# A change to a kernel

A Trainium2 kernel in Tile for eight cores. Each change is traced through the code before it is run; then its result is given, and at the end why.

## The inputs

From the reference program:

~~~python
kernel_name = 'mk_xattn_ffn_d1_seqx_r4_db638b'
~~~

The reference program's inputs, by name, type and shape, before any split over the cores:

~~~text
x: bfloat16 [16, 256, 256]
ctx_1024: bfloat16 [16, 256, 256]
L0_xattn_igate_kernel: bfloat16 [768, 8]
L0_xattn_igate_bias: bfloat16 [8]
L0_xattn_fgate_kernel: bfloat16 [768, 8]
L0_xattn_fgate_bias: bfloat16 [8]
L0_xattn_outnorm_weight: bfloat16 [8, 32]
L0_ffn_w12: bfloat16 [8, 1024, 256]
L0_ffn_w3: bfloat16 [8, 256, 512]
L0_ffn_gate_w: bfloat16 [8, 256]
~~~

## The kernel

This version passes the check below. Parts that the changes do not touch are left out, as marked.

~~~python
import math
from contextlib import ExitStack
import concourse.bass as bass
import concourse.tile as tile
from concourse import mybir
from concourse.libnrt import PhysicalAddress, get_dma_mask_from_physical, logical_to_physical_core_id
BF = mybir.dt.bfloat16
F32 = mybir.dt.float32
U32 = mybir.dt.uint32
I32 = mybir.dt.int32
ALU = mybir.AluOpType
ACT = mybir.ActivationFunctionType
AX = mybir.AxisListType
ENG = mybir.EngineType
GROUPS = [list(range(8))]
MESH = ("core_a", "core_b", "hbm")
C = 64
# ... lines 18 to 24 left out
def kernel(tc, ins, outs):
    nc = tc.nc
    V, S, G, T = nc.vector, nc.scalar, nc.gpsimd, nc.tensor
# ... lines 28 to 31 left out
    with (
        tc.sbuf_pool(name="const", bufs=1) as cp,
        tc.sbuf_pool(name="work", bufs=2) as wp,
        tc.psum_pool(name="psA", bufs=2) as psA,
        tc.psum_pool(name="psB", bufs=2) as psB,
        tc.psum_pool(name="psH", bufs=1) as psH,
        tc.psum_pool(name="psM", bufs=1) as psM,
        ExitStack() as stack,
    ):
        x_sb = cp.tile([128, 4, 256], BF, name="x_sb")
        c_sb = cp.tile([128, 4, 256], BF, name="c_sb")
        wraw = cp.tile([128, 2, 6, 8], BF, name="wraw")
        w12_sb = cp.tile([128, 8, 256], BF, name="w12_sb")
        w3_sb = cp.tile([128, 2, 512], BF, name="w3_sb")
        braw = cp.tile([48, 1], BF, name="braw")
        ow_sb = cp.tile([128, 256], BF, name="ow_sb")
        gw_sb = cp.tile([8, 256], BF, name="gw_sb")
        nc.sync.dma_start(out=x_sb[:], in_=x[:, :, :].rearrange("b (s p) d -> p (b s) d", p=128))
        nc.scalar.dma_start(out=c_sb[:], in_=ctx[:, :, :].rearrange("b (s p) d -> p (b s) d", p=128))
        nc.sync.dma_start(out=wraw[:, 0], in_=ins[pre + "fgate_kernel"][:, :].rearrange("(k p) n -> p k n", p=128))
        nc.sync.dma_start(out=wraw[:, 1], in_=ins[pre + "igate_kernel"][:, :].rearrange("(k p) n -> p k n", p=128))
        G.memset(braw[:], 0.0)
        for b in range(2):
            for r0, nm in ((0, "fgate_bias"), (32, "igate_bias")):
                nc.scalar.dma_start(
                    out=braw[r0 + 8 * b : r0 + 8 * b + 8, 0:1], in_=ins[pre + nm][:].rearrange("(n o) -> n o", o=1)
                )
        nc.sync.dma_start(out=w12_sb[:], in_=ins["L0_ffn_w12"][0, :, :].rearrange("(j p) d -> p j d", p=128))
        nc.sync.dma_start(out=w3_sb[:], in_=ins["L0_ffn_w3"][0, :, :].rearrange("(j p) d -> p j d", p=128))
        nc.sync.dma_start(out=gw_sb[:], in_=ins["L0_ffn_gate_w"][:, :])
        nc.sync.dma_start(
            out=ow_sb[:], in_=ins[pre + "outnorm_weight"][:, :].rearrange("h d -> (h d)").partition_broadcast(128)
        )
        S.preload_act_table_set("natural_log_exp_and_others")
        dif = cp.tile([128, 128], F32, name="dif")
        iotaC = cp.tile([128, C], BF, name="iotaC")
        iota8 = cp.tile([128, 2, 8], F32, name="iota8")
        d16 = cp.tile([128, 16], F32, name="d16")
        ident = cp.tile([128, 128], BF, name="ident")
        identf = cp.tile([128, 128], F32, name="identf")
        neg = cp.tile([128, 4, 128], BF, name="neg")
        tri = cp.tile([128, 128], BF, name="tri")
        cen = cp.tile([128, 128], BF, name="cen")
        sel16 = cp.tile([48, 16], F32, name="sel16")
        sel = cp.tile([48, 16, 128], BF, name="sel")
        m2 = cp.tile([48, 256], BF, name="m2")
        wz = cp.tile([128, 2, 6, 48], BF, name="wz")
        bias = cp.tile([48, 1], F32, name="bias")
        v1 = cp.tile([128, 4, 8, 33], BF, name="v1")
        cTm = [cp.tile([128, 4, 2, 256], BF, name=f"cTm{b}") for b in range(2)]
        sb_ = [cp.tile([128, 2, 4, 33], BF, name=f"sb{b}") for b in range(2)]
        G.iota(dif[:], [[1, 128]], base=0, channel_multiplier=-1, allow_small_or_imprecise_dtypes=True)
        G.iota(d16[:], [[1, 16]], base=0, channel_multiplier=-1, allow_small_or_imprecise_dtypes=True)
        G.memset(wz[:], 0.0)
        G.memset(cen[:], 0.0)
        for k in range(4):
            G.memset(cen[32 * k : 32 * k + 32, 32 * k : 32 * k + 32], -1.0 / 32.0)
        G.memset(v1[:, :, :, 32:33], 1.0)
        for b in range(2):
            for g in range(2):
                c0 = 32 * g + 8 * b
                G.tensor_copy(wz[:, b, :, c0 : c0 + 8], wraw[:, g])
        G.memset(m2[:], 0.0)
        st6 = cp.tile([128, 4, 6], F32, name="st6")
        mv = cp.tile([128, 4, 2], F32, name="mv")
        lnv = cp.tile([128, 4], F32, name="lnv")
        rs = cp.tile([128, 4], F32, name="rs")
        q_sb = cp.tile([128, 4, 256], BF, name="q_sb")
        cT = [cp.tile([128, 2, 256], BF, name=f"cT{b}") for b in range(2)]
        qT = [cp.tile([128, 2, 256], BF, name=f"qT{b}") for b in range(2)]
        wT = [cp.tile([128, 1024], BF, name=f"wT{k}") for k in range(3)]
        wall = [cp.tile([128, 8, 1024], BF, name=f"wall{k}") for k in range(3)]
        af = cp.tile([16, 256], F32, name="af")
        mf = cp.tile([16, 256], F32, name="mf")
        ef = cp.tile([16, 256], F32, name="ef")
        lf = cp.tile([16, 256], F32, name="lf")
        cs = cp.tile([16, 256], F32, name="cs")
        av = cp.tile([16, 256], F32, name="av")
        mm = cp.tile([16, 256], F32, name="mm")
        rr = cp.tile([16, 4, 128], F32, name="rr")
        aT = cp.tile([128, 2, 16], F32, name="aT")
        wf = cp.tile([128, 4, 16], F32, name="wf")
        def transp(ps, src, b):
            for dt in range(2):
                for st in range(2):
                    T.transpose(ps[:, dt, 128 * st : 128 * st + 128], src[:, 2 * b + st, 128 * dt : 128 * dt + 128], ident[:])
        def masked_keys(b):
            for k in range(4):
                G.tensor_copy(cTm[b][32 * k : 32 * k + 32, k], cT[b][32 * k : 32 * k + 32])
        with tc.manual_schedule(engines={ENG.DVE, ENG.PE, ENG.Activation}):
            V.tensor_scalar(ident[:], dif[:], 0.0, None, ALU.is_equal)
            V.memset(cTm[0][:], 0.0)
            V.tensor_tensor(cen[:], cen[:], ident[:], ALU.add)
            for i in range(4):
                V.bn_stats(st6[:, i], x_sb[:, i])
            for i in range(4):
                V.bn_aggr(mv[:, i], st6[:, i])
            S.activation(lnv[:], mv[:, :, 1], ACT.Ln, bias=1e-5)
            S.activation(rs[:], lnv[:], ACT.Exp, scale=-0.5)
            V.tensor_scalar(identf[:], dif[:], 0.0, None, ALU.is_equal)
            V.tensor_scalar(sel16[:], d16[0:48], 0.0, None, ALU.is_equal)
            V.scalar_tensor_tensor(sel16[:], d16[0:48], -32.0, sel16[:], ALU.is_equal, ALU.add)
            pc = [psA.tile([128, 2, 256], BF, name="pm") for _ in range(2)]
            for b in range(2):
                transp(pc[b], c_sb, b)
            for b in range(2):
                S.copy(cT[b][:], pc[b][:])
            for i in range(4):
                V.tensor_scalar(q_sb[:, i], x_sb[:, i], mv[:, i, 0:1], rs[:, i : i + 1], ALU.subtract, ALU.mult)
            gp = psM.tile([48, 256], F32, name="yp")
            n = 0
            for b in range(2):
# ... lines 144 to 154 stand in the diff
            pq_ = [psB.tile([128, 2, 256], BF, name="pq") for _ in range(2)]
            for b in range(2):
                transp(pq_[b], q_sb, b)
            V.tensor_scalar(sel[:], sel16[:].unsqueeze(2).to_broadcast([48, 16, 128]), -1.0, None, ALU.mult)
            S.copy(qT[0][:], pq_[0][:])
            V.tensor_copy(qT[1][:], pq_[1][:])
            pw = psM.tile([128, 1024], BF, name="rt")
            for j in range(8):
                T.transpose(pw[:, 128 * j : 128 * j + 128], w12_sb[:, j, 0:128], ident[:])
            for b in range(2):
                for k in range(2):
                    T.matmul(gp[:], wz[:, b, k], qT[b][:, k], start=False, stop=(n == 11))
                    n += 1
            V.tensor_copy(bias[:], braw[:])
            V.tensor_copy(wT[0][:], pw[:])
            S.activation(af[:], gp[0:16], ACT.Abs, bias=bias[0:16])
            V.tensor_scalar(mf[:], gp[0:16], bias[0:16], 0.0, ALU.add, ALU.min)
            S.activation(ef[:], af[:], ACT.Exp, scale=-1.0)
            S.activation(lf[:], ef[:], ACT.Ln, bias=1.0)
            pw1 = psM.tile([128, 1024], BF, name="rt")
            for j in range(8):
                T.transpose(pw1[:, 128 * j : 128 * j + 128], w12_sb[:, j, 128:256], ident[:])
            V.tensor_copy(wT[1][:], pw1[:])
            V.tensor_tensor_scan(cs[:], mf[:], lf[:], 0.0, ALU.add, ALU.subtract)
# ... lines 179 to 185 stand in the diff
                    T.transpose(pw2[:, 256 * ht + 128 * j : 256 * ht + 128 * j + 128], w3_sb[:, j, 128 * ht : 128 * ht + 128], ident[:])
            S.copy(wT[2][:], pw2[:])
            V.tensor_copy(m2[0:16], mm[:])
            V.tensor_tensor(m2[32:48], mm[:], m2[0:16], ALU.subtract)
            M0 = mm[:, 127:128]
            V.tensor_scalar(rr[:, 0], av[:, 0:128], M0, HL, ALU.subtract, ALU.subtract)
            V.tensor_scalar(rr[:, 1], mm[:, 128:256], -1.0, M0, ALU.mult, ALU.add)
            V.scalar_tensor_tensor(rr[:, 2:4].rearrange("p a c -> p (a c)"), mm[:], -1.0, cs[:], ALU.mult, ALU.subtract)
            tps = psM.tile([128, 6, 16], F32, name="yp")
            for st in range(2):
                T.transpose(tps[:, st], av[:, 128 * st : 128 * st + 128], identf[0:16, 0:16])
            for st in range(4):
                T.transpose(tps[:, 2 + st], rr[:, st], identf[0:16, 0:16])
            V.tensor_scalar(aT[:], tps[:, 0:2], -HL, None, ALU.add)
            S.activation(wf[:], tps[:, 2:6], ACT.Exp)
            V.tensor_scalar(wf[:, 2:4], wf[:, 2:4], 4e12, None, ALU.min)
        for k in range(4):
            G.tensor_scalar(neg[:, k], dif[:], 0.0, -1e30, ALU.is_lt, ALU.mult)
        masked_keys(0)
        G.memset(cTm[1][:], 0.0)
        o_sb = [cp.tile([128, 2, 256], BF, name=f"o_sb{b}") for b in range(2)]
        oall = [cp.tile([128, 8, 512], BF, name=f"oall{b}") for b in range(2)]
        cc = stack.enter_context(
            tc.collective(replica_groups=GROUPS, shared_outs=[w[:] for w in wall] + [o[:] for o in oall], sems=5)
        )
        for k in range(3):
            inc = cc.remote_dma_broadcast_einops(wall[k][:], wT[k][:], remote_sem=cc.sems[k], repeat="R p f -> S p R f")
            cc.wait_inc(cc.sems[k], inc, acquire=[wall[k][:]])
        masked_keys(1)
        for b in range(2):
            G.memset(sb_[b][:], 0.0)
        G.tensor_scalar(tri[:], dif[:], 0.0, None, ALU.is_gt)
        G.iota(iotaC[:], [[1, C]], base=-256, channel_multiplier=0, allow_small_or_imprecise_dtypes=True)
        G.iota(iota8[:, 0], [[1, 8]], base=0, channel_multiplier=0, allow_small_or_imprecise_dtypes=True)
        G.iota(
            iota8[:, 1].rearrange("p (a j) -> p a j", j=2), [[2, 4], [-1, 2]], base=1, channel_multiplier=0,
            allow_small_or_imprecise_dtypes=True,
        )
        x1 = cp.tile([128, 4, 256], F32, name="x1")
        xln = cp.tile([128, 4, 256], BF, name="xln")
        gwT = cp.tile([128, 2, 8], F32, name="gwT")
        Gb = [cp.tile([128, 2, 8, C], BF, name=f"Gb{b}") for b in range(2)]
        Gw = [cp.tile([128, 2, 8, C], BF, name=f"Gw{b}") for b in range(2)]
        GT = [cp.tile([128, 2, 4, 128], BF, name=f"GT{b}") for b in range(2)]
        def rsqrt_dve(name, v, shape):
            y = wp.tile(shape, F32, name=name + "y")
            t = wp.tile(shape, F32, name=name + "t")
            yi = y[:].bitcast(I32)
            V.tensor_scalar(yi, v[:].bitcast(I32), 1, None, ALU.logical_shift_right)
            V.tensor_scalar(yi, yi, -1.0, float(0x5F3759DF), ALU.mult, ALU.add)
            for _ in range(3):
                V.tensor_tensor(t[:], y[:], y[:], ALU.mult)
# ... lines 238 to 460 stand in the diff
            for arm in tc.SwitchCoreId([ENG.Pool], n=256):
                rank = arm.logical % 8
                first = arm.logical - rank
                dst = phys(first, arm)
                pa = PhysicalAddress.from_phys(dst)
                cc.remote_dma(
                    oall[b][:, rank], o_sb[b][:].rearrange("p i d -> p (i d)"),
                    remote_sem=cc.sems[3 + b], pid=pa.pnc, routing_id=pa.rid,
                    dma_engine_mask=get_dma_mask_from_physical(arm.pa.phys, dst),
                )
                if rank == 0:
                    inc = sum(bin(get_dma_mask_from_physical(phys(first + r, arm), dst)).count("1") for r in range(8))
                    cc.wait_inc(cc.sems[3 + b], inc, acquire=[oall[b][:]])
            ov = out[:, :, :].rearrange("(r b) (s p) d -> p r b s d", b=2, p=128)
# ... lines 475 to 487 stand in the diff
~~~

## The check

Each version is built for the chip and then run in the instruction-level simulator with its race detector on. The run must end, and the outputs must be finite and agree with the reference within bounds. A version can fail by a data race, a semaphore race, a deadlock, NaN or inf, wrong values, a read of memory that it has not written, or a refusal by the build. The simulator fills memory that was never written with NaN and refuses most reads of bytes that still belong to an earlier tile. Tile gives a tile its slot at its first write; tiles of one tag take their slots in the order in which the code first writes them, while other ready work may be reordered; a deadlock over slots is found when the kernel is built.

## Change 1, to the kernel above

~~~diff
--- before.py
+++ after.py
@@ -144,11 +144,11 @@
                 for k in range(2, 6):
                     T.matmul(gp[:], wz[:, b, k], cT[b][:, k % 2], start=(n == 0), stop=False)
                     n += 1
-            vp = psH.tile([128, 4, 256], F32, name="H")
+            vp = [psH.tile([128, 2, 256], F32, name=f"H{k}") for k in range(2)]
             for i in range(4):
                 for dt in range(2):
                     T.matmul(
-                        vp[:, i, 128 * dt : 128 * dt + 128],
+                        vp[i // 2][:, i % 2, 128 * dt : 128 * dt + 128],
                         cT[i // 2][:, dt, 128 * (i % 2) : 128 * (i % 2) + 128],
                         cen[:], start=True, stop=True,
                     )
@@ -179,7 +179,7 @@
             V.scalar_tensor_tensor(av[:], gp[32:48], bias[32:48], cs[:], ALU.add, ALU.subtract)
             V.tensor_tensor_scan(mm[:], av[:], av[:], -3.0e38, ALU.max, ALU.max)
             for j in range(2):
-                S.copy(v1[:, 2 * j : 2 * j + 2, :, 0:32], vp[:, 2 * j : 2 * j + 2].rearrange("p i (h d) -> p i h d", h=8))
+                S.copy(v1[:, 2 * j : 2 * j + 2, :, 0:32], vp[j][:].rearrange("p i (h d) -> p i h d", h=8))
             pw2 = psM.tile([128, 1024], BF, name="rt")
             for ht in range(4):
                 for j in range(2):
@@ -238,223 +238,233 @@
                 V.scalar_tensor_tensor(t[:], t[:], -0.5, v[:], ALU.mult, ALU.mult)
                 V.scalar_tensor_tensor(y[:], t[:], 1.5, y[:], ALU.add, ALU.mult)
             return y
-        def state(b):
-            v1s = wp.tile([128, 8, 33], BF, name="v1s")
-            V.tensor_tensor(v1s[:], v1[:, 2 * b], wf[:, 0, 8 * b : 8 * b + 8].unsqueeze(2).to_broadcast([128, 8, 33]), ALU.mult)
-            sp = psM.tile([128, 2, 4, 33], F32, name="yp")
-            for dt in range(2):
-                T.matmul(sp[:, dt], c_sb[:, 2 * b, 128 * dt : 128 * dt + 128], v1s[:, 4 * dt : 4 * dt + 4], start=True, stop=True)
-            for k in range(4):
-                r = slice(32 * k, 32 * k + 32)
-                if k % 2:
-                    S.copy(sb_[b][r, :, k], sp[r, :, k])
-                else:
-                    V.tensor_copy(sb_[b][r, :, k], sp[r, :, k])
-            hp = psM.tile([128, 8, 33], F32, name="yp")
-            for dt in range(2):
-                T.matmul(hp[:, 4 * dt : 4 * dt + 4], qT[b][:, dt, 128:256], sb_[b][:, dt], start=True, stop=True)
-            hs = wp.tile([128, 8, 33], BF, name="hs")
-            V.tensor_tensor(hs[:], hp[:], wf[:, 1, 8 * b : 8 * b + 8].unsqueeze(2).to_broadcast([128, 8, 33]), ALU.mult)
-            return hs
-        def attention(b):
-            H = psH.tile([128, 2, 8, 64], F32, name="H")
-            hs = None
-            for p in range(4):
-                pm = psA.tile([128, 2, 256], F32, name="pm")
-                pq = psB.tile([128, 2, 256], F32, name="pq")
-                D = wp.tile([128, 2, 256], BF, name="D")
-                Cm = wp.tile([128, 2, 256], BF, name="Cm")
-                for j in range(2):
-                    T.matmul(pm[:, j], sel[:, 8 * b + 2 * p + j], m2[:], start=(j == 0), stop=False, skip_group_check=True)
-                T.matmul(pm[:].rearrange("p j c -> p (j c)"), ident[:], neg[:], start=False, stop=True, skip_group_check=True)
-                for j in range(2):
-                    h = 2 * p + j
-                    for t in range(2):
-                        sl = slice(128 * t, 128 * t + 128)
-                        T.matmul(pq[:, j, sl], cTm[b][:, h % 4, h // 4, sl], qT[b][:, h // 4, sl], start=True, stop=True)
-                for t in range(2):
-                    for j in range(2):
-                        bh = 8 * b + 2 * p + j
-                        sl = slice(128 * t, 128 * t + 128)
-                        S.activation(D[:, j, sl], pm[:, j, sl], ACT.Exp, bias=aT[:, t, bh : bh + 1])
+        class Batch:
+            def __init__(self, b):
+                self.b = b
+                self.Cm, self.H = {}, {}
+            def A(self, g):
+                b, t, k = self.b, g // 2, g % 2
+                sl = slice(128 * t, 128 * t + 128)
+                pm = psA.tile([128, 4, 128], F32, name="pm")
+                pq = psB.tile([128, 4, 128], F32, name="pq")
+                D = wp.tile([128, 4, 128], BF, name="D")
+                Cm = self.Cm[g] = wp.tile([128, 4, 128], BF, name="Cm")
+                for j in range(4):
+                    T.matmul(pm[:, j], sel[:, 8 * b + 4 * k + j], m2[:, sl], start=(j == 0), stop=False, skip_group_check=True)
+                T.matmul(pm[:], ident[:], neg[:], start=False, stop=True, skip_group_check=True)
+                for j in range(4):
+                    T.matmul(pq[:, j], cTm[b][:, j, k, sl], qT[b][:, k, sl], start=True, stop=True)
+                for j in range(4):
+                    bh = 8 * b + 4 * k + j
+                    S.activation(D[:, j], pm[:, j], ACT.Exp, bias=aT[:, t, bh : bh + 1])
                 V.tensor_tensor(Cm[:], D[:], pq[:], ALU.mult)
-                for t in range(2):
-                    for j in range(2):
-                        h = 2 * p + j
-                        T.matmul(
-                            H[:, t, h, 0:33], Cm[:, j, 128 * t : 128 * t + 128], v1[:, 2 * b + t, h],
-                            start=(h == 0), stop=(t == 0), skip_group_check=True,
-                        )
-                if p == 0:
-                    hs = state(b)
-            T.matmul(H[:, 1, :, 0:33], ident[:], hs[:], start=False, stop=True, skip_group_check=True)
-            n = wp.tile([128, 2, 8], F32, name="n")
-            ssq = wp.tile([128, 2, 8], F32, name="ssq")
-            hw = wp.tile([128, 2, 8, 32], F32, name="hw")
-            sq = wp.tile([128, 2, 8, 32], F32, name="sq")
-            S.activation(sq[:], H[:, :, :, 0:32], ACT.Square)
-            V.scalar_tensor_tensor(n[:], H[:, :, :, 32], -1.0, wf[:, 2:4, 8 * b : 8 * b + 8], ALU.mult, ALU.max)
-            V.tensor_tensor(n[:], n[:], H[:, :, :, 32], ALU.max)
-            V.tensor_scalar(n[:], n[:], 1e-6, 1e-3, ALU.add, ALU.mult)
-            V.tensor_tensor(n[:], n[:], n[:], ALU.mult)
-            V.tensor_reduce(ssq[:], sq[:], AX.X, ALU.add)
-            vr = wp.tile([128, 2, 8], F32, name="vr")
-            V.scalar_tensor_tensor(vr[:], ssq[:], 1.0 / 32.0, n[:], ALU.mult, ALU.add)
-            V.tensor_tensor(
-                hw[:], H[:, :, :, 0:32],
-                ow_sb[:].rearrange("p (h d) -> p h d", h=8).unsqueeze(1).to_broadcast([128, 2, 8, 32]), ALU.mult,
-            )
-            lv = wp.tile([128, 2, 8], F32, name="lv")
-            rh = wp.tile([128, 2, 8], F32, name="rh")
-            S.activation(lv[:], vr[:], ACT.Ln)
-            S.activation(rh[:], lv[:], ACT.Exp, scale=-0.5)
-            t_ = wp.tile([128, 2, 256], F32, name="t")
-            for st in range(2):
-                i = 2 * b + st
+            def PV(self, g):
+                b, t, k = self.b, g // 2, g % 2
+                if k == 0:
+                    self.H[t] = psH.tile([128, 8, 64], F32, name=f"H{t}")
+                H = self.H[t]
+                for j in range(4):
+                    h = 4 * k + j
+                    T.matmul(H[:, h, 0:33], self.Cm[g][:, j], v1[:, 2 * b + t, h], start=(h == 0), stop=(t == 0), skip_group_check=True)
+            def st1(self):
+                b = self.b
+                self.v1s = wp.tile([128, 8, 33], BF, name="v1s")
                 V.tensor_tensor(
-                    t_[:, st].rearrange("p (h d) -> p h d", h=8), hw[:, st],
-                    rh[:, st].unsqueeze(2).to_broadcast([128, 8, 32]), ALU.mult,
+                    self.v1s[:], v1[:, 2 * b], wf[:, 0, 8 * b : 8 * b + 8].unsqueeze(2).to_broadcast([128, 8, 33]), ALU.mult
                 )
-                V.tensor_tensor(x1[:, i], t_[:, st], x_sb[:, i], ALU.add)
-        def router_weights():
-            gsum = cp.tile([8, 1], F32, name="gsum")
-            V.tensor_reduce(gsum[:], gw_sb[:], AX.X, ALU.add)
-            gwc = cp.tile([8, 256], F32, name="gwc")
-            V.scalar_tensor_tensor(gwc[:], gsum[:].to_broadcast([8, 256]), -1.0 / 256.0, gw_sb[:], ALU.mult, ALU.add)
-            gps2 = psM.tile([128, 2, 8], F32, name="rt")
-            for dt in range(2):
-                T.transpose(gps2[:, dt], gwc[:, 128 * dt : 128 * dt + 128], identf[0:8, 0:8])
-            V.tensor_copy(gwT[:], gps2[:])
-        def router(b):
-            xb = x1[:, 2 * b : 2 * b + 2]
-            xps = psM.tile([128, 2, 2, 128], F32, name="rt")
-            for st in range(2):
+            def st2(self):
+                b = self.b
+                sp = psM.tile([128, 2, 4, 33], F32, name="yp")
                 for dt in range(2):
-                    T.transpose(xps[:, st, dt], xb[:, st, 128 * dt : 128 * dt + 128], identf[:])
-            xT = wp.tile([128, 2, 2, 128], F32, name="xT")
-            S.copy(xT[:], xps[:])
-            sps = psM.tile([128, 2, 8], F32, name="rt")
-            for st in range(2):
+                    T.matmul(
+                        sp[:, dt], c_sb[:, 2 * b, 128 * dt : 128 * dt + 128], self.v1s[:, 4 * dt : 4 * dt + 4], start=True, stop=True
+                    )
+                for k in range(4):
+                    r = slice(32 * k, 32 * k + 32)
+                    if k % 2:
+                        S.copy(sb_[b][r, :, k], sp[r, :, k])
+                    else:
+                        V.tensor_copy(sb_[b][r, :, k], sp[r, :, k])
+            def st3(self):
+                b = self.b
+                hp = psM.tile([128, 8, 33], F32, name="yp")
                 for dt in range(2):
-                    T.matmul(sps[:, st], xT[:, st, dt], gwT[:, dt], start=(dt == 0), stop=(dt == 1))
-            s6 = wp.tile([128, 2, 6], F32, name="s6")
-            mv2 = wp.tile([128, 2, 2], F32, name="mv2")
-            for st in range(2):
-                V.bn_stats(s6[:, st], xb[:, st])
-            for st in range(2):
-                V.bn_aggr(mv2[:, st], s6[:, st])
-            if b == 0:
-                lv2 = wp.tile([128, 2], F32, name="lv2")
-                S.activation(lv2[:], mv2[:, :, 1], ACT.Ln, bias=1e-5)
-                rs2 = wp.tile([128, 2], F32, name="rs2")
-                S.activation(rs2[:], lv2[:], ACT.Exp, scale=-0.5)
-            else:
-                ve = wp.tile([128, 2], F32, name="ve")
-                V.tensor_scalar(ve[:], mv2[:, :, 1], 1e-5, None, ALU.add)
-                rs2 = rsqrt_dve("rs2", ve, [128, 2])
-            for st in range(2):
-                V.tensor_scalar(xln[:, 2 * b + st], xb[:, st], mv2[:, st, 0:1], rs2[:, st : st + 1], ALU.subtract, ALU.mult)
-            mx = wp.tile([128, 2, 8], F32, name="mx")
-            ix = wp.tile([128, 2, 8], U32, name="ix")
-            sc = wp.tile([128, 2, 8], F32, name="sc")
-            V.tensor_copy(sc[:], sps[:])
-            for st in range(2):
-                V.max(mx[:, st], sc[:, st])
-            for st in range(2):
-                V.max_index(ix[:, st], mx[:, st], sc[:, st])
-            ixf = wp.tile([128, 2, 2], F32, name="ixf")
-            V.tensor_copy(ixf[:], ix[:, :, 0:2])
-            mk = wp.tile([128, 2, 2, 8], F32, name="mk")
-            V.tensor_tensor(
-                mk[:],
-                iota8[:].unsqueeze(2).to_broadcast([128, 2, 2, 8]),
-                ixf[:].unsqueeze(3).to_broadcast([128, 2, 2, 8]),
-                ALU.is_equal,
-            )
-            msk = wp.tile([128, 2, 8], BF, name="msk")
-            V.tensor_tensor(msk[:], mk[:, :, 0], mk[:, :, 1], ALU.add)
-            pps = psM.tile([128, 2, 8], F32, name="rt")
-            T.matmul(pps[:], tri[:], msk[:], start=True, stop=True)
-            dd = wp.tile([128, 2], F32, name="dd")
-            V.tensor_tensor(dd[:], mx[:, :, 1], mx[:, :, 0], ALU.subtract)
-            V.tensor_tensor(dd[:], dd[:], rs2[:], ALU.mult)
-            pp = wp.tile([128, 2, 2], F32, name="pp")
-            if b == 0:
-                ee = wp.tile([128, 2], F32, name="ee")
-                S.activation(ee[:], dd[:], ACT.Exp)
-                dn = wp.tile([128, 2], F32, name="dn")
-                V.tensor_scalar(dn[:], ee[:], 1.0, None, ALU.add)
-            else:
-                th = wp.tile([128, 2], F32, name="th")
-                S.activation(th[:], dd[:], ACT.Tanh, scale=0.5)
-            posm = wp.tile([128, 2, 8], F32, name="posm")
-            V.scalar_tensor_tensor(posm[:], msk[:], -256.0, pps[:], ALU.mult, ALU.add)
-            for st in range(2):
+                    T.matmul(hp[:, 4 * dt : 4 * dt + 4], qT[b][:, dt, 128:256], sb_[b][:, dt], start=True, stop=True)
+                self.hs = wp.tile([128, 8, 33], BF, name="hs")
                 V.tensor_tensor(
-                    Gb[b][:, st],
-                    iotaC[:].unsqueeze(1).to_broadcast([128, 8, C]),
-                    posm[:, st].unsqueeze(2).to_broadcast([128, 8, C]),
+                    self.hs[:], hp[:], wf[:, 1, 8 * b : 8 * b + 8].unsqueeze(2).to_broadcast([128, 8, 33]), ALU.mult
+                )
+            def st4(self):
+                T.matmul(self.H[1][:, :, 0:33], ident[:], self.hs[:], start=False, stop=True, skip_group_check=True)
+            def T1(self, t):
+                b, H = self.b, self.H[t]
+                n = wp.tile([128, 8], F32, name="n")
+                ssq = wp.tile([128, 8], F32, name="ssq")
+                sq = wp.tile([128, 8, 32], F32, name="sq")
+                self.hw = wp.tile([128, 8, 32], F32, name="hw")
+                self.vr = wp.tile([128, 8], F32, name="vr")
+                S.activation(sq[:], H[:, :, 0:32], ACT.Square)
+                V.scalar_tensor_tensor(n[:], H[:, :, 32], -1.0, wf[:, 2 + t, 8 * b : 8 * b + 8], ALU.mult, ALU.max)
+                V.tensor_tensor(n[:], n[:], H[:, :, 32], ALU.max)
+                V.tensor_scalar(n[:], n[:], 1e-6, 1e-3, ALU.add, ALU.mult)
+                V.tensor_tensor(n[:], n[:], n[:], ALU.mult)
+                V.tensor_reduce(ssq[:], sq[:], AX.X, ALU.add)
+                V.scalar_tensor_tensor(self.vr[:], ssq[:], 1.0 / 32.0, n[:], ALU.mult, ALU.add)
+                V.tensor_tensor(self.hw[:], H[:, :, 0:32], ow_sb[:].rearrange("p (h d) -> p h d", h=8), ALU.mult)
+            def T2(self, t):
+                i = 2 * self.b + t
+                lv = wp.tile([128, 8], F32, name="lv")
+                rh = wp.tile([128, 8], F32, name="rh")
+                t_ = wp.tile([128, 256], F32, name="t")
+                S.activation(lv[:], self.vr[:], ACT.Ln)
+                S.activation(rh[:], lv[:], ACT.Exp, scale=-0.5)
+                V.tensor_tensor(
+                    t_[:].rearrange("p (h d) -> p h d", h=8), self.hw[:], rh[:].unsqueeze(2).to_broadcast([128, 8, 32]), ALU.mult
+                )
+                V.tensor_tensor(x1[:, i], t_[:], x_sb[:, i], ALU.add)
+            def R1(self, t):
+                b, i = self.b, 2 * self.b + t
+                if t == 0:
+                    self.rt = psM.tile([128, 2, 256], F32, name="rt")
+                    self.s6 = wp.tile([128, 2, 6], F32, name="s6")
+                    self.mv2 = wp.tile([128, 2, 2], F32, name="mv2")
+                    self.mx = wp.tile([128, 2, 8], F32, name="mx")
+                    self.ix = wp.tile([128, 2, 8], U32, name="ix")
+                    self.xT = wp.tile([128, 2, 2, 128], F32, name="xT")
+                for dt in range(2):
+                    T.transpose(self.rt[:, t, 128 * dt : 128 * dt + 128], x1[:, i, 128 * dt : 128 * dt + 128], identf[:])
+                S.copy(self.xT[:, t].rearrange("p a c -> p (a c)"), self.rt[:, t])
+                V.bn_stats(self.s6[:, t], x1[:, i])
+                V.bn_aggr(self.mv2[:, t], self.s6[:, t])
+            def R2(self, t):
+                sps = self.rt[:, t, 0:8]
+                for dt in range(2):
+                    T.matmul(sps, self.xT[:, t, dt], gwT[:, dt], start=(dt == 0), stop=(dt == 1))
+                V.max(self.mx[:, t], sps)
+                V.max_index(self.ix[:, t], self.mx[:, t], sps)
+            def R3(self):
+                b = self.b
+                self.mk = wp.tile([128, 2, 2, 8], F32, name="mk")
+                V.tensor_tensor(
+                    self.mk[:],
+                    iota8[:].unsqueeze(2).to_broadcast([128, 2, 2, 8]),
+                    self.ix[:, :, 0:2].unsqueeze(3).to_broadcast([128, 2, 2, 8]),
                     ALU.is_equal,
                 )
-            if b == 0:
-                V.reciprocal(pp[:, :, 0], dn[:])
-                V.tensor_tensor(pp[:, :, 1], ee[:], pp[:, :, 0], ALU.mult)
-            else:
-                V.tensor_scalar(pp[:, :, 0], th[:], -0.5, 0.5, ALU.mult, ALU.add)
-                V.tensor_scalar(pp[:, :, 1], th[:], 0.5, 0.5, ALU.mult, ALU.add)
-            tk = wp.tile([128, 2, 2, 8], F32, name="tk")
-            V.tensor_tensor(tk[:], mk[:], pp[:].unsqueeze(3).to_broadcast([128, 2, 2, 8]), ALU.mult)
-            tw = wp.tile([128, 2, 8], BF, name="tw")
-            V.tensor_tensor(tw[:], tk[:, :, 0], tk[:, :, 1], ALU.add)
-            for st in range(2):
-                G.tensor_tensor(Gw[b][:, st], Gb[b][:, st], tw[:, st].unsqueeze(2).to_broadcast([128, 8, C]), ALU.mult)
-            gtp = psM.tile([128, 2, 4, 128], BF, name="rt")
-            for st in range(2):
-                for p in range(4):
-                    T.transpose(gtp[:, st, p], Gw[b][:, st, 2 * p : 2 * p + 2].rearrange("p e c -> p (e c)"), ident[:])
-            V.tensor_copy(GT[b][:], gtp[:])
-        def experts(b):
-            xg = wp.tile([128, 2, 4, 4, C], BF, name="xg")
-            for st in range(2):
-                for dt in range(2):
-                    ps = (psA if dt == 0 else psB).tile([128, 4, 2, C], F32, name="pm" if dt == 0 else "pq")
-                    T.matmul(ps[:], xln[:, 2 * b + st, 128 * dt : 128 * dt + 128], Gb[b][:, st], start=True, stop=True)
-                    if st == 0:
-                        S.copy(xg[:, dt, :, 0:4:3], ps[:])
-                    else:
-                        V.tensor_copy(xg[:, dt, :, 2], ps[:, :, 0])
-                        V.tensor_copy(xg[:, dt, :, 1], ps[:, :, 1])
-            acc = accs[:, b]
-            for p in range(4):
-                yp = psM.tile([128, 2, 256], F32, name="yp")
-                for j in range(2):
-                    e = 2 * p + j
-                    h1 = psA.tile([128, 4, 2 * C], F32, name="pm")
-                    h2 = psB.tile([128, 4, 2 * C], F32, name="pq")
-                    for half, hp in ((0, h1), (1, h2)):
-                        for ht in range(4):
-                            for dt in range(2):
-                                c0 = 512 * half + 128 * ht
-                                T.matmul(
-                                    hp[:, ht], wall[dt][:, e, c0 : c0 + 128],
-                                    xg[:, dt, p, 2 * j : 2 * j + 2].rearrange("p a c -> p (a c)"),
-                                    start=(dt == 0), stop=(dt == 1),
-                                )
-                    sl = wp.tile([128, 4, 2 * C], BF, name="sl")
-                    S.activation(sl[:], h1[:], ACT.Silu)
-                    hid = wp.tile([128, 4, 2 * C], BF, name="hid")
-                    V.tensor_tensor(hid[:], sl[:], h2[:], ALU.mult)
+                msk = self.msk = wp.tile([128, 2, 8], BF, name="msk")
+                V.tensor_tensor(msk[:], self.mk[:, :, 0], self.mk[:, :, 1], ALU.add)
+                self.pps = self.rt[:, 0, 16:32].rearrange("p (a e) -> p a e", a=2)
+                T.matmul(self.pps, tri[:], msk[:], start=True, stop=True)
+            def R4(self):
+                b, mv2 = self.b, self.mv2
+                rs2 = wp.tile([128, 2], F32, name="rs2")
+                if b == 0:
+                    lv2 = wp.tile([128, 2], F32, name="lv2")
+                    S.activation(lv2[:], mv2[:, :, 1], ACT.Ln, bias=1e-5)
+                    S.activation(rs2[:], lv2[:], ACT.Exp, scale=-0.5)
+                else:
+                    ve = wp.tile([128, 2], F32, name="ve")
+                    V.tensor_scalar(ve[:], mv2[:, :, 1], 1e-5, None, ALU.add)
+                    rs2 = rsqrt_dve("rs2", ve, [128, 2])
+                self.rs2 = rs2
+                for t in range(2):
+                    G.tensor_scalar(
+                        xln[:, 2 * b + t], x1[:, 2 * b + t], mv2[:, t, 0:1], rs2[:, t : t + 1], ALU.subtract, ALU.mult
+                    )
+            def R5(self):
+                b = self.b
+                posm = wp.tile([128, 2, 8], F32, name="posm")
+                V.scalar_tensor_tensor(posm[:], self.msk[:], -256.0, self.pps, ALU.mult, ALU.add)
+                for t in range(2):
+                    V.tensor_tensor(
+                        Gb[b][:, t],
+                        iotaC[:].unsqueeze(1).to_broadcast([128, 8, C]),
+                        posm[:, t].unsqueeze(2).to_broadcast([128, 8, C]),
+                        ALU.is_equal,
+                    )
+            def R6(self):
+                b, mx, mk = self.b, self.mx, self.mk
+                dd = wp.tile([128, 2], F32, name="dd")
+                V.tensor_tensor(dd[:], mx[:, :, 1], mx[:, :, 0], ALU.subtract)
+                V.tensor_tensor(dd[:], dd[:], self.rs2[:], ALU.mult)
+                pp = wp.tile([128, 2, 2], F32, name="pp")
+                if b == 0:
+                    ee = wp.tile([128, 2], F32, name="ee")
+                    S.activation(ee[:], dd[:], ACT.Exp)
+                    dn = wp.tile([128, 2], F32, name="dn")
+                    V.tensor_scalar(dn[:], ee[:], 1.0, None, ALU.add)
+                    V.reciprocal(pp[:, :, 0], dn[:])
+                    V.tensor_tensor(pp[:, :, 1], ee[:], pp[:, :, 0], ALU.mult)
+                else:
+                    th = wp.tile([128, 2], F32, name="th")
+                    S.activation(th[:], dd[:], ACT.Tanh, scale=0.5)
+                    V.tensor_scalar(pp[:, :, 0], th[:], -0.5, 0.5, ALU.mult, ALU.add)
+                    V.tensor_scalar(pp[:, :, 1], th[:], 0.5, 0.5, ALU.mult, ALU.add)
+                tk = wp.tile([128, 2, 2, 8], F32, name="tk")
+                V.tensor_tensor(tk[:], mk[:], pp[:].unsqueeze(3).to_broadcast([128, 2, 2, 8]), ALU.mult)
+                tw = wp.tile([128, 2, 8], BF, name="tw")
+                V.tensor_tensor(tw[:], tk[:, :, 0], tk[:, :, 1], ALU.add)
+                for t in range(2):
+                    G.tensor_tensor(Gw[b][:, t], Gb[b][:, t], tw[:, t].unsqueeze(2).to_broadcast([128, 8, C]), ALU.mult)
+            def R7(self):
+                b = self.b
+                gtp = psM.tile([128, 2, 4, 128], BF, name="rt")
+                for t in range(2):
+                    for p in range(4):
+                        T.transpose(gtp[:, t, p], Gw[b][:, t, 2 * p : 2 * p + 2].rearrange("p e c -> p (e c)"), ident[:])
+                S.copy(GT[b][:], gtp[:])
+            def gather(self):
+                b = self.b
+                self.xg = wp.tile([128, 2, 4, 4, C], BF, name="xg")
+                for st in range(2):
+                    for dt in range(2):
+                        ps = (psA if dt == 0 else psB).tile([128, 4, 2, C], F32, name="pm" if dt == 0 else "pq")
+                        T.matmul(ps[:], xln[:, 2 * b + st, 128 * dt : 128 * dt + 128], Gb[b][:, st], start=True, stop=True)
+                        if st == 0:
+                            S.copy(self.xg[:, dt, :, 0:4:3], ps[:])
+                        else:
+                            V.tensor_copy(self.xg[:, dt, :, 2:0:-1], ps[:])
+                self.acc = psH.tile([128, 2, 256], F32, name=f"H{b}")
+                self.hid, self.yp = {}, {}
+            def F1(self, e):
+                p, j = e // 2, e % 2
+                h1 = psA.tile([128, 4, 2 * C], F32, name="pm")
+                h2 = psB.tile([128, 4, 2 * C], F32, name="pq")
+                for half, hp in ((0, h1), (1, h2)):
                     for ht in range(4):
-                        T.matmul(yp[:, j], hid[:, ht], wall[2][:, e, 256 * ht : 256 * ht + 256], start=(ht == 0), stop=(ht == 3))
-                Y = wp.tile([128, 2, 256], BF, name="Y")
-                S.copy(Y[0:64], yp[0:64])
-                V.tensor_copy(Y[64:128, 1], yp[64:128, 0])
-                V.tensor_copy(Y[64:128, 0], yp[64:128, 1])
+                        for dt in range(2):
+                            c0 = 512 * half + 128 * ht
+                            T.matmul(
+                                hp[:, ht], wall[dt][:, e, c0 : c0 + 128],
+                                self.xg[:, dt, p, 2 * j : 2 * j + 2].rearrange("p a c -> p (a c)"),
+                                start=(dt == 0), stop=(dt == 1),
+                            )
+                sl = wp.tile([128, 4, 2 * C], BF, name="sl")
+                S.activation(sl[:], h1[:], ACT.Silu)
+                self.hid[e] = wp.tile([128, 4, 2 * C], BF, name="hid")
+                V.tensor_tensor(self.hid[e][:], sl[:], h2[:], ALU.mult)
+            def F2(self, e):
+                p, j = e // 2, e % 2
+                if j == 0:
+                    self.yp[p] = psM.tile([128, 2, 256], F32, name="yp")
+                yp = self.yp[p]
+                for ht in range(4):
+                    T.matmul(
+                        yp[:, j], self.hid[e][:, ht], wall[2][:, e, 256 * ht : 256 * ht + 256], start=(ht == 0), stop=(ht == 3)
+                    )
+                if j == 1:
+                    self.Y = wp.tile([128, 2, 256], BF, name="Y")
+                    S.copy(self.Y[0:64], yp[0:64])
+                    V.tensor_copy(self.Y[64:128, 1::-1], yp[64:128])
+            def F3(self, p):
                 for st in range(2):
                     T.matmul(
-                        acc[:, st], GT[b][:, st, p], Y[:, st], start=(p == 0 and st == 0), stop=(p == 3), skip_group_check=True
+                        self.acc[:, st], GT[self.b][:, st, p], self.Y[:, st],
+                        start=(p == 0 and st == 0), stop=(p == 3), skip_group_check=True,
                     )
-            V.tensor_tensor(o_sb[b][:], x1[:, 2 * b : 2 * b + 2], acc[:], ALU.add)
+            def F4(self):
+                b = self.b
+                V.tensor_tensor(o_sb[b][:], x1[:, 2 * b : 2 * b + 2], self.acc[:], ALU.add)
         pid = nc.sync.partition_id()
         def send(b):
             phys = lambda lg, arm: logical_to_physical_core_id(lg, arm.node_id_4, trn_type="TRN2")
@@ -475,13 +485,99 @@
             with tc.If(pid == 0):
                 for r in range(8):
                     nc.sync.dma_start(out=ov[:, r, b], in_=oall[b][:, r].rearrange("p (i d) -> p i d", i=2))
-        router_weights()
-        attention(0)
-        router(0)
-        attention(1)
-        router(1)
-        accs = psH.tile([128, 2, 2, 256], F32, name="H")
-        experts(0)
-        send(0)
-        experts(1)
-        send(1)
+        X, Z = Batch(0), Batch(1)
+        with tc.manual_schedule(engines={ENG.DVE, ENG.PE, ENG.Activation}):
+            gsum = cp.tile([8, 1], F32, name="gsum")
+            gwc = cp.tile([8, 256], F32, name="gwc")
+            X.A(0)
+            X.st1()
+            X.A(1)
+            X.st2()
+            X.PV(0)
+            X.A(2)
+            X.st3()
+            X.PV(1)
+            X.T1(0)
+            X.A(3)
+            X.PV(2)
+            X.T2(0)
+            V.tensor_reduce(gsum[:], gw_sb[:], AX.X, ALU.add)
+            V.scalar_tensor_tensor(gwc[:], gsum[:].to_broadcast([8, 256]), -1.0 / 256.0, gw_sb[:], ALU.mult, ALU.add)
+            Z.A(0)
+            X.PV(3)
+            X.st4()
+            X.T1(1)
+            gps2 = psM.tile([128, 2, 8], F32, name="yp")
+            for dt in range(2):
+                T.transpose(gps2[:, dt], gwc[:, 128 * dt : 128 * dt + 128], identf[0:8, 0:8])
+            V.tensor_copy(gwT[:], gps2[:])
+            X.R1(0)
+            X.T2(1)
+            Z.A(1)
+            X.R2(0)
+            X.R1(1)
+            Z.st1()
+            Z.PV(0)
+            X.R2(1)
+            Z.A(2)
+            X.R3()
+            X.R4()
+            X.R5()
+            Z.st2()
+            Z.PV(1)
+            X.R6()
+            Z.st3()
+            Z.A(3)
+            Z.T1(0)
+            Z.PV(2)
+            Z.PV(3)
+            Z.st4()
+            Z.T2(0)
+            X.gather()
+            Z.T1(1)
+            Z.T2(1)
+            X.F1(0)
+            Z.R1(0)
+            X.F1(1)
+            Z.R1(1)
+            X.R7()
+            X.F2(0)
+            Z.R2(0)
+            Z.R2(1)
+            X.F1(2)
+            X.F2(1)
+            Z.R3()
+            X.F1(3)
+            X.F3(0)
+            X.F2(2)
+            Z.R4()
+            Z.R5()
+            X.F1(4)
+            X.F2(3)
+            Z.R6()
+            X.F1(5)
+            X.F3(1)
+            X.F2(4)
+            X.F1(6)
+            X.F2(5)
+            Z.R7()
+            X.F1(7)
+            X.F3(2)
+            X.F2(6)
+            Z.gather()
+            X.F2(7)
+            Z.F1(0)
+            X.F3(3)
+            X.F4()
+            send(0)
+            Z.F1(1)
+            Z.F2(0)
+            for e in range(2, 8):
+                Z.F1(e)
+                if e % 2 == 1:
+                    Z.F3((e - 3) // 2)
+                Z.F2(e - 1)
+            Z.F2(7)
+            Z.F3(3)
+            Z.F4()
+            send(1)
~~~

### Trace

1. The diff, hunk by hunk.
 - Hunk 1: `vp` becomes two tiles of tags `H0` and `H1`, `[128, 2, 256]` F32, 2048 bytes each.
 - Hunk 2: the `v1` copies read `vp[j]`.
 - Hunk 3: `state`, `attention`, `router` and `experts` become methods of `Batch`. PSUM tags touched are `pm`, `pq`, `H0`, `H1`, `yp`, `rt`. SBUF `work` tags hold two slots each. `xln` moves to the Pool engine, and the index tile is read as U32.
 - Hunk 4: the calls become a hand-ordered list for two batches under `manual_schedule` for DVE, PE and Activation.
 - Collective code and its semaphores are not altered.

2. Do the PSUM banks fit? `psA` has `pm` with 2 slots and `psB` has `pq` with 2. `psH` has `H0` and `H1` with 1 each, and `psM` has `yp` and `rt` with 1 each. That is 2 + 2 + 2 + 2 = 8 banks, and no tile exceeds 2048 bytes. Eight banks of 2 KiB per partition exist, so the count is exact.

3. `vp` indexing: for i = 0, `vp[0][:, 0]`; i = 1, `vp[0][:, 1]`; i = 2, `vp[1][:, 0]`; i = 3, `vp[1][:, 1]`. Copy j takes `vp[j]` into `v1[:, 2j : 2j+2]`, the same rows as before. Both reads stand in the earlier block, before `X.PV(0)` writes `H0` again.

4. Accumulation in `A`. For j = 0 the matmul carries `start`, clearing the bits of the whole bank; j = 1..3 find clear bits and overwrite their 128 columns; then `T.matmul(pm[:], ident[:], neg[:], start=False, ...)` adds over 4 × 128 = 512 columns. The Trainium skill's PSUM page states that one start on the first matmul of a bank lets later groups with disjoint columns overwrite. In `PV`, `start=(h == 0)` lies in the k = 0 call, and each t has its own bank. For t = 1, `st4` adds `hs` over 8 × 33 = 264 columns after `X.PV(3)`. The sums are those of the old code, with h = 4k + j matching `h % 4`, `h // 4`.

5. Is a `Cm` slot overwritten too early, or waited on in a cycle? Two slots serve A0, A1, A2, A3 and then Z's four. `X.A(2)` follows `X.PV(0)`; `X.A(3)` follows `X.PV(1)`; `Z.A(0)` follows `X.PV(2)`; `Z.A(1)` follows `X.PV(3)`; `Z.A(2)` follows `Z.PV(0)`; `Z.A(3)` follows `Z.PV(1)`. Every reuse comes after the last reader in the listed order.

6. Tags `H0` and `H1`, one slot each. `X.T1(0)` reads `H0` before `Z.PV(0)` writes the next tile. `X.T1(1)` precedes `Z.PV(2)` for `H1`. X's `acc` has tag `H0` and is first written in `X.F3(0)`, after `Z.T1(0)`. Z's `acc` has tag `H1`, first written in `Z.F3(0)` near the end, after `Z.T1(1)`. No wait points backwards here.

7. Tag `yp`, one slot: `sp`, `hp`, then `gps2`, then Z's `sp` and `hp`, then X's `yp[0]` at `X.F2(0)`. Each has its readers listed ahead of the next first write. `X.F2(1)` evacuates `yp[0]` before `X.F2(2)`, and `X.F2(7)` precedes `Z.F2(0)`.

8. In the hand-ordered block, tag `rt`, one slot, is used by two kinds of tile: `self.rt` in `R1`, and `gtp = psM.tile([128, 2, 4, 128], BF, name="rt")` in `R7`. X's `self.rt` is first written in `X.R1(0)` and last read in `X.R5`, through `self.pps`. `Z.R1(0)` comes after `X.R5`, so Z's tile can take the slot.

9. The call order from there is:
 `X.F1(0)`, `Z.R1(0)`, `X.F1(1)`, `Z.R1(1)`, `X.R7()`, `X.F2(0)`, `Z.R2(0)`, `Z.R2(1)`.
 At `Z.R1(0)` the line `T.transpose(self.rt[:, t, ...], ...)` gives Z's tile the only slot of `rt`. The next tile of that tag to be written is `gtp`, in `X.R7()`. Can it get the slot?

10. The slot returns only after every accessor of Z's `self.rt`. Those still to come are `T.matmul(sps, self.xT[:, t, dt], ...)` in `Z.R2(0)` and `Z.R2(1)` with `sps = self.rt[:, t, 0:8]`, their `V.max` and `V.max_index`, the `pps` matmul in `Z.R3`, and the read of `self.pps` in `Z.R5`. All stand after `X.R7()`.

11. Might PE run those matmuls first? The block is `tc.manual_schedule(engines={ENG.DVE, ENG.PE, ENG.Activation})`, so PE keeps the written order, and the transposes into `gtp` and the matmuls of `Z.R2` are both PE instructions. The transposes need a slot held until `Z.R2`, `Z.R3` and `Z.R5` are done, while `Z.R2` is queued behind the transposes. Nor can the tags be served in another order: `Z.R1(0)` writes first. The line `tc.psum_pool(name="psM", bufs=1)` closes off a second slot. This is a cycle, with no dependence on timing.

12. Remaining places. `hid` has two slots: `X.F2(0)` precedes `X.F1(2)`, `X.F2(1)` precedes `X.F1(3)`, and so on to `X.F2(5)` before `X.F1(7)`. `self.Y` is set in `X.F2(1)` and read by `X.F3(0)` before `X.F2(3)` replaces it; the later pairs keep that pattern. In Z's loop e = 3 runs `F3(0)` after `F2(1)` at e = 2.

13. New operands. `V.max` and `V.max_index` read `sps` in PSUM as their single PSUM input. `G.tensor_scalar` for `xln` touches SBUF only (`x1`, `mv2`, `rs2`). The U32 `ix` enters `is_equal` with values 0..7, exact in fp32. For Z, the first `rs2` tile is never written or read, because `rsqrt_dve` replaces it. The negative steps `2:0:-1` and `1::-1` select (2, 1) and (1, 0), the pairs the old copies wrote separately.

14. Weighing. The one fault found is the single `rt` slot held by Z from `Z.R1(0)` while `X.R7()` asks for it ahead of Z's remaining uses on PE. It is certain on every schedule and arises while slots are assigned at build, before any data could be wrong. The forecast is a deadlock over slots, reported by the build.

Verdict before the run: it deadlocks (chance of passing: 3 in 100).

### Result

The version deadlocked.

~~~text
concourse.bass_interp.DeadlockException: Deadlock detected!
Tile rt_790 (needed by I-791, InstMatmult from kernel.py::414) is waiting for a slot of tag 'rt' (without tag= or offset=, a tile's tag is its name) of pool 'psM' (bufs=1); all of that tag's slots are held by rt_752.
If the tiles on a line above must be live at the same time, raise bufs= for their tag or give some of them another tag.
Core 0, ins I-792, InstMatmult from kernel.py::414 deadlocked waiting for instruction I-791, InstMatmult from kernel.py::414 to start in instruction I-792
Core 0, ins I-793, InstMatmult from kernel.py::414 deadlocked waiting for instruction I-792, InstMatmult from kernel.py::414 to start in instruction I-793
Core 0, ins I-795, InstMatmult from kernel.py::414 deadlocked waiting for instruction I-793, InstMatmult from kernels/tile_own_7
~~~

## Trying a fix

Steps 8 to 11 of the trace found this. In the message, `rt_790` is X's `gtp`, needed by the transpose I-791 at kernel line 414, and `rt_752` is Z's `self.rt`. The repair runs `X.R7()` before `Z.R1(0)`. The message is cut at I-795.

~~~diff
--- before.py
+++ after.py
@@ -538,8 +538,8 @@
             Z.T2(1)
             X.F1(0)
+            X.R7()
             Z.R1(0)
             X.F1(1)
             Z.R1(1)
-            X.R7()
             X.F2(0)
             Z.R2(0)
~~~

`X.R5` has ended the use of X's router tile, and `X.R6` has supplied `Gw`, so `gtp` can be written and copied before Z's tile takes the slot. Z's own `gtp` follows `Z.R5`. The recount of `yp`, `H0`, `H1`, `hid` and `Y` shows no backward wait, and the bank total stays at eight. The remaining risk is a fault the build stopped short of, in the new operands or in `send(0)` inside the manual block. Chance of passing: 85 in 100.

The patched version passed the check.

The pass confirms that claiming `rt` for `gtp` before `Z.R1(0)` cures the fault; the patched version was not run on a chip. The interleaving stays, except that `X.R7()`, whose transposes wait for `Gw`, now stands right after `X.F1(0)`, ahead of Z's `R1` calls and `X.F1(1)`. By the code, placing `X.R7()` before `X.F1(0)`, still after `X.R6()`, would also break the cycle; that order was not run. The new operands passed with it.

## Why change 1 failed

A single-slot tag passes to its next tile only after every accessor of the present one. When both stand on an engine kept in written order, those accessors must be listed before the next tile's first write. The rule comes from the code and the message. In the kernel before the change, `router(0)` was written whole before `router(1)`, so its `gtp` came before batch 1's `rt` tiles.

On a chip. The build stops while the instructions are being ordered, so no program exists and nothing reaches a chip.

The trace in hindsight. The forecast of a deadlock was right, and by the real cause. Steps 8 to 11 decided it, and they hold.

The patched version keeps the lines that steps 3 to 7, 12 and 13 examined, and its pass agrees with their conclusions in the simulator. None of the deciding steps rested on left-out lines or a guess.

To carry over. When two batches are interleaved by hand under a fixed engine order, list each single-slot tag's tiles in order of first write, and check that no use of one tile has to wait, directly or through other engines, for the next tile's first write. A use on the engine that makes that write must therefore be listed before it, including when different methods share the tag.
